# A change to a kernel

A Trainium2 kernel in Tile for eight cores. Each change is traced through the code before it is run; then its result is given, and at the end why.

## The inputs

From the reference program:

~~~python
kernel_name = 'mk_xattn_ffn_d1_seqx_r8_581a45'
~~~

The reference program's inputs, by name, type and shape, before any split over the cores:

~~~text
x: bfloat16 [16, 128, 256]
ctx_2048: bfloat16 [16, 128, 256]
L0_xattn_theta_w: bfloat16 [64, 128]
L0_xattn_theta_b: bfloat16 [64]
L0_xattn_phi_w: bfloat16 [64, 128]
L0_xattn_phi_b: bfloat16 [64]
L0_xattn_g_w: bfloat16 [64, 128]
L0_xattn_g_b: bfloat16 [64]
L0_xattn_ln_gamma: bfloat16 [64, 256]
L0_xattn_ln_beta: bfloat16 [64, 256]
L0_xattn_out_w: bfloat16 [128, 64]
L0_xattn_out_b: bfloat16 [128]
L0_ffn_Wg: bfloat16 [16, 256]
L0_ffn_W1: bfloat16 [16, 176, 256]
L0_ffn_W3: bfloat16 [16, 176, 256]
L0_ffn_W2: bfloat16 [16, 256, 176]
L0_ffn_Ws1: bfloat16 [352, 256]
L0_ffn_Ws3: bfloat16 [352, 256]
L0_ffn_Ws2: bfloat16 [256, 352]
~~~

## The kernel

This version passes the check below. Lines that stand in the diff are not repeated here, as marked.

~~~python
import concourse.bass as bass
import concourse.tile as tile
from concourse import mybir
from concourse.masks import make_identity
BF = mybir.dt.bfloat16
F32 = mybir.dt.float32
F32R = mybir.dt.float32r
# ... lines 8 to 392 stand in the diff
~~~

## The check

Each version is built for the chip and then run in the instruction-level simulator with its race detector on. The run must end, and the outputs must be finite and agree with the reference within bounds. A version can fail by a data race, a semaphore race, a deadlock, NaN or inf, wrong values, a read of memory that it has not written, or a refusal by the build. The simulator fills memory that was never written with NaN and refuses most reads of bytes that still belong to an earlier tile. Tile gives a tile its slot at its first write; tiles of one tag take their slots in the order in which the code first writes them, while other ready work may be reordered; a deadlock over slots is found when the kernel is built.

## Change 1, to the kernel above

~~~diff
--- before.py
+++ after.py
@@ -8,385 +8,437 @@
 ALU = mybir.AluOpType
 ACT = mybir.ActivationFunctionType
 AX = mybir.AxisListType
+ET = mybir.EngineType
 RG = [list(range(8))]
 EPS = 1e-5
 NE = 16
 INTER = 176
 SH = 352
+SHP = 384
 HALF = 8 * INTER
 def input_shard_spec():
     c8 = ("core_a", "core_b", "hbm")
     return {"x": (c8, None, None), "ctx_2048": (c8, None, None)}
 def kernel(tc, ins, outs):
     nc = tc.nc
-    out = outs[0]
     W = {k.replace("L0_", ""): v for k, v in ins.items()}
+    order = {ET.PE, ET.Activation, ET.DVE, ET.Pool, ET.SP}
     with tc.tile_pool(name="c", bufs=1) as cp, tc.tile_pool(name="w", bufs=2) as wp, tc.tile_pool(
         name="m", bufs=6
-    ) as mp, tc.tile_pool(name="ps", bufs=6, space=bass.MemoryType.PSUM) as pp, tc.tile_pool(
-        name="py", bufs=2, space=bass.MemoryType.PSUM
-    ) as yp:
-        def ps(shape, dt, name):
-            return pp.tile(shape, dt, name=name, tag="ps")
-        xt = cp.tile([128, 2, 256], BF, name="xt")
-        ct = cp.tile([128, 2, 256], BF, name="ct")
-        nc.sync.dma_start(out=xt[:], in_=W["x"].rearrange("b p t -> p b t"))
-        nc.scalar.dma_start(out=ct[:], in_=W["ctx_2048"].rearrange("b p t -> p b t"))
-        phT_b = cp.tile([128, 64], BF, name="phT_b")
-        thT_b = cp.tile([128, 64], BF, name="thT_b")
-        gT_b = cp.tile([128, 64], BF, name="gT_b")
-        nc.sync.dma_start_transpose(out=phT_b[:], in_=W["xattn_phi_w"][:, :])
-        nc.sync.dma_start_transpose(out=thT_b[:], in_=W["xattn_theta_w"][:, :])
-        nc.sync.dma_start_transpose(out=gT_b[:], in_=W["xattn_g_w"][:, :])
-        gb_bc = cp.tile([128, 64], BF, name="gb_bc")
-        thb = cp.tile([64, 1], BF, name="thb")
-        outb = cp.tile([128, 1], BF, name="outb")
-        ow_n = cp.tile([128, 64], BF, name="ow_n")
-        nc.gpsimd.dma_start(out=thb[:], in_=W["xattn_theta_b"][:].unsqueeze(1))
-        nc.gpsimd.dma_start(out=gb_bc[:], in_=W["xattn_g_b"][:].unsqueeze(0).to_broadcast([128, 64]))
-        nc.gpsimd.dma_start(out=outb[:], in_=W["xattn_out_b"][:].unsqueeze(1))
-        nc.gpsimd.dma_start(out=ow_n[:], in_=W["xattn_out_w"][:, :])
-        W2n = cp.tile([128, NE, 2, INTER], BF, name="W2n")
-        w2src = W["ffn_W2"].rearrange("e (p r) i -> p e (r i)", r=2)
+    ) as mp, tc.tile_pool(name="ps", bufs=8, space=bass.MemoryType.PSUM) as pp, tc.manual_schedule(engines=order):
+        body(nc, tc, W, outs[0], cp, wp, mp, pp)
+def body(nc, tc, W, out, cp, wp, mp, pp):
+    v, s, g, pe = nc.vector, nc.scalar, nc.gpsimd, nc.tensor
+    def ps(shape, dt, name):
+        return pp.tile(shape, dt, name=name, tag="ps")
+    xt = cp.tile([128, 2, 256], BF, name="xt")
+    ct = cp.tile([128, 2, 256], BF, name="ct")
+    nat = cp.tile([128, 3, 128], BF, name="nat")
+    v.memset(nat[64:128], 0.0)
+    thb = cp.tile([128, 1], BF, name="thb")
+    v.memset(thb[64:128], 0.0)
+    nc.sync.dma_start(out=xt[:], in_=W["x"].rearrange("b p t -> p b t"))
+    nc.scalar.dma_start(out=ct[:], in_=W["ctx_2048"].rearrange("b p t -> p b t"))
+    for i, n in enumerate(("theta_w", "phi_w", "g_w")):
+        nc.scalar.dma_start(out=nat[0:64, i], in_=W["xattn_" + n][:, :])
+    s.preload_act_table_set("natural_log_exp_and_others")
+    ident = cp.tile([128, 128], BF, name="ident")
+    make_identity(nc, ident[:])
+    gb_bc = cp.tile([128, 64], BF, name="gb_bc")
+    outb = cp.tile([128, 1], BF, name="outb")
+    ow_n = cp.tile([128, 64], BF, name="ow_n")
+    gam = cp.tile([64, 256], BF, name="gam")
+    bet = cp.tile([64, 256], BF, name="bet")
+    Wg_n = cp.tile([16, 256], BF, name="Wg_n")
+    g.dma_start(out=thb[0:64], in_=W["xattn_theta_b"][:].unsqueeze(1))
+    g.dma_start(out=gb_bc[:], in_=W["xattn_g_b"][:].unsqueeze(0).to_broadcast([128, 64]))
+    g.dma_start(out=ow_n[:], in_=W["xattn_out_w"][:, :])
+    g.dma_start(out=outb[:], in_=W["xattn_out_b"][:].unsqueeze(1))
+    g.dma_start(out=Wg_n[:], in_=W["ffn_Wg"][:, :])
+    g.dma_start(out=gam[:], in_=W["xattn_ln_gamma"][:, :])
+    g.dma_start(out=bet[:], in_=W["xattn_ln_beta"][:, :])
+    W2n = cp.tile([128, NE, 2, INTER], BF, name="W2n")
+    w2src = W["ffn_W2"].rearrange("e (p r) i -> p e (r i)", r=2)
+    for h in range(2):
+        s.dma_start(
+            out=W2n[:, 8 * h : 8 * h + 8].rearrange("p e r i -> p e (r i)"), in_=w2src[:, 8 * h : 8 * h + 8]
+        )
+    Ws2n = cp.tile([128, 2, SH], BF, name="Ws2n")
+    s.dma_start(out=Ws2n[:].rearrange("p r i -> p (r i)"), in_=W["ffn_Ws2"].rearrange("(p r) i -> p (r i)", r=2))
+    Ws1T = cp.tile([128, 2, SHP], BF, name="Ws1T")
+    Ws3T = cp.tile([128, 2, SHP], BF, name="Ws3T")
+    for t, n in ((Ws1T, "ffn_Ws1"), (Ws3T, "ffn_Ws3")):
+        v.memset(t[:, :, SH:SHP], 0.0)
+        nc.sync.dma_start_transpose(out=t[:, :, 0:SH], in_=W[n][:, :])
+    W1T = cp.tile([128, 2, NE * INTER], BF, name="W1T")
+    W3T = cp.tile([128, 2, NE * INTER], BF, name="W3T")
+    for h in range(2):
+        for t, n in ((W1T, "ffn_W1"), (W3T, "ffn_W3")):
+            nc.sync.dma_start_transpose(
+                out=t[:, :, h * HALF : (h + 1) * HALF],
+                in_=W[n].rearrange("e i d -> (e i) d")[h * HALF : (h + 1) * HALF, :],
+            )
+    epsb = cp.tile([128, 1], F32, name="epsb")
+    v.memset(epsb[:], EPS)
+    avg = cp.tile([128, 128], F32, name="avg")
+    v.memset(avg[:], 1.0 / 128.0)
+    gm8 = [cp.tile([128, 8], F32, name=f"gm8_{b}") for b in range(2)]
+    gx = [cp.tile([128, 2, 66], F32R, name=f"gx{b}") for b in range(2)]
+    for b in range(2):
+        v.memset(gm8[b][:], -1.0)
+        v.memset(gx[b][:, :, 64:66].bitcast(F32), 1.0)
+    identf = cp.tile([128, 128], F32, name="identf")
+    v.tensor_copy(identf[:], ident[:])
+    def rstd(var_ap, name, n, scale=1.0):
+        ln = wp.tile([128, n], F32, name=name + "_l")
+        s.activation(out=ln[:], in_=var_ap, func=ACT.Ln, bias=epsb[:], scale=scale)
+        r = wp.tile([128, n], F32, name=name + "_r")
+        s.activation(out=r[:], in_=ln[:], func=ACT.Exp, scale=-0.5)
+        return r
+    W2T = cp.tile([128, 22, 256], BF, name="W2T")
+    Ws2T = cp.tile([128, 3, 256], BF, name="Ws2T")
+    W2r = cp.tile([128, 2, NE, INTER], BF, name="W2r")
+    def w2_relay(q):
+        v.tensor_copy(W2r[:, :, 4 * q : 4 * q + 4].rearrange("p r e i -> p e r i"), W2n[:, 4 * q : 4 * q + 4])
+    def w2_chunk(h, j0):
+        nj = min(2, 11 - j0)
+        tp = ps([128, 2, 2, 128], BF, "w2p")
+        for jj in range(nj):
+            for r in range(2):
+                src = W2r[:, r, 8 * h : 8 * h + 8].rearrange("p e i -> p (e i)")[:, j0 + jj : HALF : 11]
+                pe.transpose(tp[:, jj, r], src, ident[:])
+        s.copy(
+            W2T[:, 11 * h + j0 : 11 * h + j0 + nj].rearrange("i j (p r) -> i j r p", r=2),
+            tp[:, 0:nj],
+        )
+    def ws2_chunk(j0, nj):
+        n = 128 if j0 == 0 else 96
+        tp = ps([128, 2, 2, 128], BF, "ws2p")
+        for jj in range(nj):
+            for r in range(2):
+                pe.transpose(tp[0:n, jj, r], Ws2n[:, r, 128 * (j0 + jj) : 128 * (j0 + jj) + n], ident[:])
+        s.copy(Ws2T[0:n, j0 : j0 + nj].rearrange("i j (p r) -> i j r p", r=2), tp[0:n, 0:nj])
+    fill = [lambda h=h, j=j: w2_chunk(h, j) for h in range(2) for j in range(0, 11, 2)]
+    fill += [lambda: ws2_chunk(0, 2), lambda: ws2_chunk(2, 1)]
+    def filler(n=1):
+        for _ in range(n):
+            if fill:
+                fill.pop(0)()
+    thbp = cp.tile([128, 1], F32, name="thbp")
+    thT = cp.tile([128, 128], BF, name="thT")
+    phT = cp.tile([128, 128], F32R, name="phT")
+    gT = cp.tile([128, 64], F32R, name="gT")
+    wtp = ps([128, 3, 128], BF, "wtp")
+    for i in range(3):
+        pe.transpose(wtp[:, i], nat[:, i], ident[:])
+    s.copy(thT[:], wtp[:, 0])
+    s.copy(phT[:], wtp[:, 1])
+    s.copy(gT[:], wtp[:, 2, 0:64])
+    st1 = cp.tile([128, 2, 6], F32, name="st1")
+    mv1 = cp.tile([128, 2, 2], F32, name="mv1")
+    S = [{}, {}]
+    for b in range(2):
+        v.bn_stats(out=st1[:, b], in_=xt[:, b])
+        v.bn_aggr(out=mv1[:, b], in_=st1[:, b])
+        S[b]["r1"] = rstd(mv1[:, b, 1:2], "ln1", 1)
+        if b == 0:
+            v.tensor_copy(thbp[:], thb[:])
+    xc = cp.tile([128, 2, 256], F32, name="xc")
+    g.tensor_tensor(out=xc[:], in0=xt[:], in1=ct[:], op=ALU.add)
+    g.tensor_scalar(out=xc[:], in0=xc[:], scalar1=outb[:], scalar2=None, op0=ALU.add)
+    def a_theta(b):
+        d = S[b]
+        thp = ps([128, 256], F32, "thp")
+        pe.matmul(thp[:], thT[:], ct[:, b], start=True, stop=True)
+        d["th"] = wp.tile([128, 256], F32R, name="th")
+        s.activation(out=d["th"][:], in_=thp[:], func=ACT.Identity, bias=thbp[:])
+    def a_xn(b):
+        d = S[b]
+        d["xn"] = wp.tile([128, 256], F32R, name="xn")
+        v.tensor_scalar(
+            out=d["xn"][:], in0=xt[:, b], scalar1=mv1[:, b, 0:1], scalar2=d["r1"][:], op0=ALU.subtract, op1=ALU.mult
+        )
+    def a_phi(b):
+        d = S[b]
+        php = ps([128, 256], F32, "php")
+        pe.matmul(php[:], phT[:], d["xn"][:], start=True, stop=True)
+        d["ph"] = wp.tile([128, 256], F32R, name="ph")
+        v.tensor_copy(d["ph"][:], php[:])
+        d["gp"] = ps([128, 2, 64], F32, "gp")
+        for k in range(2):
+            pe.matmul(d["gp"][:, k], d["xn"][:, k * 128 : k * 128 + 128], gT[:], start=True, stop=True)
+    def a_scores(b):
+        d = S[b]
+        sc = ps([128, 2, 256], F32, "sc")
+        for t in range(2):
+            pe.matmul(sc[:, t], d["th"][:, t * 128 : t * 128 + 128], d["ph"][:], start=True, stop=True)
+        d["negm"] = wp.tile([128, 2], BF, name="negm")
+        v.tensor_reduce(out=d["negm"][:], in_=sc[:], axis=AX.X, op=ALU.max, negate=True)
+        v.tensor_tensor(
+            out=gx[b][:, :, 0:64], in0=d["gp"][:], in1=gb_bc[:].unsqueeze(1).to_broadcast([128, 2, 64]), op=ALU.add
+        )
+        sT = d["sT"] = ps([128, 2, 256], F32, "sT")
+        for k in range(2):
+            pe.matmul(
+                sT[:, k], d["ph"][:, k * 128 : k * 128 + 128], d["th"][:], start=(k == 0), stop=False,
+                skip_group_check=True,
+            )
+    def a_exp(b):
+        d = S[b]
+        sT = d["sT"]
+        for k in range(2):
+            for t in range(2):
+                pe.matmul(
+                    sT[:, k, t * 128 : t * 128 + 128],
+                    d["negm"][:, t : t + 1].to_broadcast([128, 128]),
+                    ident[:],
+                    start=False,
+                    stop=(k == 1 and t == 1),
+                    skip_group_check=True,
+                )
+        d["ex"] = wp.tile([128, 2, 256], F32R, name="ex")
+        s.activation(out=d["ex"][:], in_=sT[:], func=ACT.Exp)
+    def a_tx(b):
+        d = S[b]
+        tp = ps([128, 2, 66], F32, "tp")
+        for t in range(2):
+            for k in range(2):
+                pe.matmul(
+                    tp[:, t], d["ex"][:, k, t * 128 : t * 128 + 128], gx[b][:, k], start=(k == 0), stop=(k == 1)
+                )
+        ri = wp.tile([128, 2], F32, name="ri")
+        v.reciprocal(ri[:], tp[:, :, 64])
+        tx = d["tx"] = wp.tile([128, 2, 64], F32, name="tx")
+        v.tensor_tensor(
+            out=tx[:], in0=tp[:, :, 0:64], in1=ri[:].unsqueeze(2).to_broadcast([128, 2, 64]), op=ALU.mult
+        )
+        d["hp"] = ps([64, 256], F32, "hp")
+        for t in range(2):
+            pe.transpose(d["hp"][:, t * 128 : t * 128 + 128], tx[:, t], identf[:])
+    def a_lnh(b):
+        d = S[b]
+        st = wp.tile([128, 6], F32, name="st")
+        mv = wp.tile([128, 2], F32, name="mv")
+        v.bn_stats(out=st[:], in_=d["tx"][:].rearrange("p a l -> p (a l)"))
+        v.bn_aggr(out=mv[:], in_=st[:])
+        v.scalar_tensor_tensor(
+            out=mv[:, 1:2], in0=mv[:, 0:1], scalar=mv[:, 0:1], in1=mv[:, 1:2], op0=ALU.mult, op1=ALU.add
+        )
+        d["mvp"] = ps([128, 2], F32, "mvp")
+        pe.matmul(d["mvp"][:], avg[:], mv[:], start=True, stop=True)
+    def a_lnh2(b):
+        d = S[b]
+        me = wp.tile([128, 2], F32, name="me")
+        v.tensor_copy(me[:], d["mvp"][:])
+        nv = wp.tile([128, 1], F32, name="nv")
+        v.scalar_tensor_tensor(
+            out=nv[:], in0=me[:, 0:1], scalar=me[:, 0:1], in1=me[:, 1:2], op0=ALU.mult, op1=ALU.subtract
+        )
+        rs = rstd(nv[:], "lnh", 1, scale=-1.0)
+        ha = wp.tile([64, 256], F32, name="ha")
+        v.scalar_tensor_tensor(
+            out=ha[:], in0=d["hp"][:], scalar=me[0:64, 0:1], in1=gam[:], op0=ALU.subtract, op1=ALU.mult
+        )
+        v.scalar_tensor_tensor(out=ha[:], in0=ha[:], scalar=rs[0:64], in1=bet[:], op0=ALU.mult, op1=ALU.add)
+        d["hr"] = wp.tile([64, 256], F32R, name="hr")
+        v.tensor_scalar(out=d["hr"][:], in0=ha[:], scalar1=0.0, scalar2=None, op0=ALU.max)
+    def a_x1(b):
+        d = S[b]
+        wt = ps([128, 256], F32, "wt")
+        pe.matmul(wt[:], owT[:], d["hr"][:], start=True, stop=True)
+        x1 = d["x1"] = cp.tile([128, 256], F32, name=f"x1_{b}")
+        v.tensor_tensor(out=x1[:], in0=wt[:], in1=xc[:, b], op=ALU.add)
+        s2 = wp.tile([128, 6], F32, name="s2")
+        m2 = d["m2"] = wp.tile([128, 2], F32, name="m2")
+        v.bn_stats(out=s2[:], in_=x1[:])
+        v.bn_aggr(out=m2[:], in_=s2[:])
+        d["r2"] = rstd(m2[:, 1:2], "ln2", 1)
+    def a_n2(b):
+        d = S[b]
+        n2 = wp.tile([128, 256], F32, name="n2")
+        v.tensor_scalar(
+            out=n2[:], in0=d["x1"][:], scalar1=d["m2"][:, 0:1], scalar2=d["r2"][:], op0=ALU.subtract, op1=ALU.mult
+        )
+        np_ = ps([128, 2, 128], F32, "np")
+        for k in range(2):
+            pe.transpose(np_[:, k], n2[:, k * 128 : k * 128 + 128], identf[:])
+        d["nr"] = wp.tile([128, 2, 128], F32R, name="nr")
+        s.copy(d["nr"][:], np_[:])
+        d["nb"] = cp.tile([128, 2, 128], BF, name=f"nb{b}")
+        v.tensor_copy(d["nb"][:], np_[:])
+    def r_logits(b):
+        d = S[b]
+        lg = ps([128, NE], F32, "lg")
+        for k in range(2):
+            pe.matmul(lg[:], d["nr"][:, k], WgT[:, k], start=(k == 0), stop=(k == 1))
+        nm = wp.tile([128, 1], F32, name="nm")
+        v.tensor_reduce(out=nm[:], in_=lg[:], axis=AX.X, op=ALU.max, negate=True)
+        e = d["e"] = wp.tile([128, NE], F32, name="e")
+        d["se"] = wp.tile([128, 1], F32, name="se")
+        s.activation(out=e[:], in_=lg[:], func=ACT.Exp, bias=nm[:], accum_out=d["se"][:])
+    def r_pick(b):
+        d = S[b]
+        e = d["e"]
+        g8 = gm8[b]
+        v.tensor_reduce(out=g8[:, 0:4], in_=e[:].rearrange("p (g m) -> p g m", g=4), axis=AX.X, op=ALU.max)
+        gt = wp.tile([128, 8], F32, name="gt")
+        v.max(out=gt[:], in_=g8[:])
+        mk = wp.tile([128, 4, 4], F32, name="mk")
+        v.scalar_tensor_tensor(
+            out=mk[:],
+            in0=g8[:, 0:4].unsqueeze(2).to_broadcast([128, 4, 4]),
+            scalar=gt[:, 1:2],
+            in1=e[:].rearrange("p (g m) -> p g m", g=4),
+            op0=ALU.is_ge,
+            op1=ALU.mult,
+        )
+        mk2 = mk[:].rearrange("p g m -> p (g m)")
+        t8 = wp.tile([128, 8], F32, name="t8")
+        v.max(out=t8[:], in_=mk2)
+        rse = wp.tile([128, 1], F32, name="rse")
+        v.reciprocal(rse[:], d["se"][:])
+        c0 = wp.tile([128, NE], F32, name="c0")
+        v.scalar_tensor_tensor(out=c0[:], in0=mk2, scalar=t8[:, 3:4], in1=mk2, op0=ALU.is_ge, op1=ALU.mult)
+        d["c1"] = wp.tile([128, NE, 16], BF, name="c1")
+        v.tensor_scalar(
+            out=d["c1"][:], in0=c0[:].unsqueeze(2).to_broadcast([128, NE, 16]), scalar1=rse[:], scalar2=None,
+            op0=ALU.mult,
+        )
+    def r_bcast(b):
+        d = S[b]
+        cb = ps([128, 2, 128], F32, "cb")
         for h in range(2):
-            nc.scalar.dma_start(
-                out=W2n[:, 8 * h : 8 * h + 8].rearrange("p e r i -> p e (r i)"), in_=w2src[:, 8 * h : 8 * h + 8]
+            pe.matmul(
+                cb[:, h], d["c1"][:, 8 * h : 8 * h + 8].rearrange("p e q -> p (e q)"), ident[:], start=True, stop=True
             )
-        Ws2n = cp.tile([128, 2, SH], BF, name="Ws2n")
-        nc.scalar.dma_start(
-            out=Ws2n[:].rearrange("p r i -> p (r i)"), in_=W["ffn_Ws2"].rearrange("(p r) i -> p (r i)", r=2)
-        )
-        gamT = cp.tile([128, 2, 64], BF, name="gamT")
-        betT = cp.tile([128, 2, 64], BF, name="betT")
-        WgT_b = cp.tile([128, 2, NE], BF, name="WgT_b")
-        nc.sync.dma_start_transpose(out=gamT[:], in_=W["xattn_ln_gamma"][:, :])
-        nc.sync.dma_start_transpose(out=betT[:], in_=W["xattn_ln_beta"][:, :])
-        nc.sync.dma_start_transpose(out=WgT_b[:], in_=W["ffn_Wg"][:, :])
-        SHP = 384
-        Ws1T = cp.tile([128, 2, SHP], BF, name="Ws1T")
-        Ws3T = cp.tile([128, 2, SHP], BF, name="Ws3T")
-        for t, n in ((Ws1T, "ffn_Ws1"), (Ws3T, "ffn_Ws3")):
-            nc.gpsimd.memset(t[:, :, SH:SHP], 0.0)
-            nc.sync.dma_start_transpose(out=t[:, :, 0:SH], in_=W[n][:, :])
-        W1T = cp.tile([128, 2, NE * INTER], BF, name="W1T")
-        W3T = cp.tile([128, 2, NE * INTER], BF, name="W3T")
-        for h in range(2):
-            for t, n in ((W1T, "ffn_W1"), (W3T, "ffn_W3")):
-                nc.sync.dma_start_transpose(
-                    out=t[:, :, h * HALF : (h + 1) * HALF],
-                    in_=W[n].rearrange("e i d -> (e i) d")[h * HALF : (h + 1) * HALF, :],
-                )
-        ident = cp.tile([128, 128], BF, name="ident")
-        make_identity(nc, ident[:])
-        identf = cp.tile([128, 128], F32, name="identf")
-        nc.gpsimd.tensor_copy(identf[:], ident[:])
-        mhalf = cp.tile([128, 2], F32, name="mhalf")
-        nc.gpsimd.memset(mhalf[:], -0.5)
-        avg = cp.tile([128, 128], F32, name="avg")
-        nc.gpsimd.memset(avg[:], 1.0 / 128.0)
-        gm8 = [cp.tile([128, 8], F32, name=f"gm8_{b}") for b in range(2)]
-        for t in gm8:
-            nc.gpsimd.memset(t[:], -1.0)
-        def rstd_of(var_ap, name, n):
-            ve = wp.tile([128, n], F32, name=name + "_ve")
-            nc.gpsimd.tensor_scalar(out=ve[:], in0=var_ap, scalar1=EPS, scalar2=None, op0=ALU.add)
-            r = wp.tile([128, n], F32, name=name + "_r")
-            nc.gpsimd.tensor_tensor(out=r[:], in0=ve[:], in1=mhalf[:, 0:n], op=ALU.pow)
-            return r
-        st1 = cp.tile([128, 2, 6], F32, name="st1")
-        mv1 = cp.tile([128, 2, 2], F32, name="mv1")
-        for b in range(2):
-            nc.vector.bn_stats(out=st1[:, b], in_=xt[:, b])
-            nc.vector.bn_aggr(out=mv1[:, b], in_=st1[:, b])
-        r1 = rstd_of(mv1[:, :, 1], "ln1", 2)
-        phT = cp.tile([128, 128], F32R, name="phT")
-        nc.gpsimd.memset(phT[:, 64:128].bitcast(F32), 0.0)
-        nc.vector.tensor_copy(phT[:, 0:64], phT_b[:])
-        gT = cp.tile([128, 64], F32R, name="gT")
-        nc.vector.tensor_copy(gT[:], gT_b[:])
-        thT = cp.tile([128, 128], BF, name="thT")
-        nc.gpsimd.memset(thT[:, 64:128], 0.0)
-        nc.gpsimd.tensor_copy(thT[:, 0:64], thT_b[:])
-        thbp = cp.tile([128, 1], F32, name="thbp")
-        nc.gpsimd.memset(thbp[:], 0.0)
-        nc.gpsimd.tensor_copy(thbp[0:64], thb[:])
-        WgT = cp.tile([128, 2, NE], F32R, name="WgT")
-        nc.gpsimd.tensor_copy(WgT[:], WgT_b[:])
-        owT = cp.tile([64, 128], F32R, name="owT")
-        owp = ps([64, 128], BF, "owp")
-        nc.tensor.transpose(owp[:], ow_n[:], ident[:])
-        nc.scalar.copy(owT[:], owp[:])
-        xc = cp.tile([128, 2, 256], F32, name="xc")
-        nc.gpsimd.tensor_tensor(out=xc[:], in0=xt[:], in1=ct[:], op=ALU.add)
-        nc.gpsimd.tensor_scalar(out=xc[:], in0=xc[:], scalar1=outb[:], scalar2=None, op0=ALU.add)
-        gx = []
-        for b in range(2):
-            t = cp.tile([128, 2, 66], F32R, name=f"gx{b}")
-            nc.gpsimd.memset(t[:, :, 64:66].bitcast(F32), 1.0)
-            gx.append(t)
-        x1s, xT = [], []
-        def attn(b):
-            xn = wp.tile([128, 256], F32R, name="xn")
-            nc.vector.tensor_scalar(
-                out=xn[:], in0=xt[:, b], scalar1=mv1[:, b, 0:1], scalar2=r1[:, b : b + 1], op0=ALU.subtract, op1=ALU.mult
-            )
-            thp = ps([128, 256], F32, "thp")
-            nc.tensor.matmul(thp[:], thT[:], ct[:, b], start=True, stop=True)
-            th = wp.tile([128, 256], F32R, name="th")
-            nc.scalar.activation(out=th[:], in_=thp[:], func=ACT.Identity, bias=thbp[:])
-            php = ps([128, 256], F32, "php")
-            nc.tensor.matmul(php[:], phT[:], xn[:], start=True, stop=True)
-            ph = wp.tile([128, 256], F32R, name="ph")
-            nc.vector.tensor_copy(ph[:], php[:])
-            gp = ps([128, 2, 64], F32, "gp")
-            for s in range(2):
-                nc.tensor.matmul(gp[:, s], xn[:, s * 128 : s * 128 + 128], gT[:], start=True, stop=True)
-            sc = ps([128, 2, 256], F32, "sc")
-            for t in range(2):
-                nc.tensor.matmul(sc[:, t], th[:, t * 128 : t * 128 + 128], ph[:], start=True, stop=True)
-            negm = wp.tile([128, 2], BF, name="negm")
-            nc.vector.tensor_reduce(out=negm[:], in_=sc[:], axis=AX.X, op=ALU.max, negate=True)
-            nc.vector.tensor_tensor(
-                out=gx[b][:, :, 0:64], in0=gp[:], in1=gb_bc[:].unsqueeze(1).to_broadcast([128, 2, 64]), op=ALU.add
-            )
-            sT = ps([128, 2, 256], F32, "sT")
-            for s in range(2):
-                nc.tensor.matmul(
-                    sT[:, s], ph[:, s * 128 : s * 128 + 128], th[:], start=(s == 0), stop=False, skip_group_check=True
-                )
-            for s in range(2):
-                for t in range(2):
-                    nc.tensor.matmul(
-                        sT[:, s, t * 128 : t * 128 + 128],
-                        negm[:, t : t + 1].to_broadcast([128, 128]),
-                        ident[:],
-                        start=False,
-                        stop=(s == 1 and t == 1),
-                        skip_group_check=True,
+        d["cw"] = cp.tile([128, 2, 128], BF, name=f"cw{b}")
+        v.tensor_copy(d["cw"][:], cb[:])
+    def lhs1(wt, k, tl):
+        kind, i = tl
+        if kind == "s":
+            return wt[:, k, 128 * i : 128 * i + 128]
+        h, j = divmod(i, 11)
+        return wt[:, k, h * HALF + j : (h + 1) * HALF : 11]
+    gs = [("s", 0), ("s", 1), ("s", 2)]
+    gr = [[("r", 11 * h + a + q) for q in range(n)] for h in range(2) for a, n in ((0, 4), (4, 4), (8, 3))]
+    def moe_l1(b, grp):
+        nb = S[b]["nb"]
+        p1 = ps([128, 4, 128], F32, "p1")
+        p3 = ps([128, 4, 128], F32, "p3")
+        for pt, wa, wb in ((p1, W1T, Ws1T), (p3, W3T, Ws3T)):
+            for q, tl in enumerate(grp):
+                for k in range(2):
+                    pe.matmul(
+                        pt[:, q], lhs1(wb if tl[0] == "s" else wa, k, tl), nb[:, k], start=(k == 0), stop=(k == 1)
                     )
-            ex = wp.tile([128, 2, 256], F32R, name="ex")
-            nc.scalar.activation(out=ex[:], in_=sT[:], func=ACT.Exp)
-            tp = ps([128, 2, 66], F32, "tp")
-            for t in range(2):
-                for s in range(2):
-                    nc.tensor.matmul(
-                        tp[:, t], ex[:, s, t * 128 : t * 128 + 128], gx[b][:, s], start=(s == 0), stop=(s == 1)
-                    )
-            ri = wp.tile([128, 2], F32, name="ri")
-            nc.vector.reciprocal(ri[:], tp[:, :, 64])
-            tx = wp.tile([128, 2, 64], F32, name="tx")
-            nc.vector.tensor_tensor(
-                out=tx[:], in0=tp[:, :, 0:64], in1=ri[:].unsqueeze(2).to_broadcast([128, 2, 64]), op=ALU.mult
-            )
-            st = wp.tile([128, 6], F32, name="st")
-            mv = wp.tile([128, 2], F32, name="mv")
-            nc.vector.bn_stats(out=st[:], in_=tx[:].rearrange("p a l -> p (a l)"))
-            nc.vector.bn_aggr(out=mv[:], in_=st[:])
-            nc.vector.scalar_tensor_tensor(
-                out=mv[:, 1:2], in0=mv[:, 0:1], scalar=mv[:, 0:1], in1=mv[:, 1:2], op0=ALU.mult, op1=ALU.add
-            )
-            mp_ = ps([128, 2], F32, "mvp")
-            nc.tensor.matmul(mp_[:], avg[:], mv[:], start=True, stop=True)
-            me = wp.tile([128, 2], F32, name="me")
-            nc.vector.tensor_copy(me[:], mp_[:])
-            msq = wp.tile([128, 1], F32, name="msq")
-            nc.vector.tensor_tensor(out=msq[:], in0=me[:, 0:1], in1=me[:, 0:1], op=ALU.mult)
-            vv = wp.tile([128, 1], F32, name="vv")
-            nc.vector.tensor_tensor(out=vv[:], in0=me[:, 1:2], in1=msq[:], op=ALU.subtract)
-            rs = rstd_of(vv[:], "lnh", 1)
-            ha = wp.tile([128, 2, 64], F32, name="ha")
-            nc.vector.scalar_tensor_tensor(
-                out=ha[:], in0=tx[:], scalar=me[:, 0:1], in1=gamT[:], op0=ALU.subtract, op1=ALU.mult
-            )
-            hb = wp.tile([128, 2, 64], F32, name="hb")
-            nc.vector.scalar_tensor_tensor(
-                out=hb[:], in0=ha[:], scalar=rs[:], in1=betT[:], op0=ALU.mult, op1=ALU.add
-            )
-            hp = ps([64, 256], F32, "hp")
-            for t in range(2):
-                nc.tensor.transpose(hp[:, t * 128 : t * 128 + 128], hb[:, t], identf[:])
-            hr = wp.tile([64, 256], F32R, name="hr")
-            nc.scalar.activation(out=hr[:], in_=hp[:], func=ACT.Relu)
-            wt = ps([128, 256], F32, "wt")
-            nc.tensor.matmul(wt[:], owT[:], hr[:], start=True, stop=True)
-            x1 = cp.tile([128, 256], F32, name=f"x1_{b}")
-            nc.vector.tensor_tensor(out=x1[:], in0=wt[:], in1=xc[:, b], op=ALU.add)
-            x1s.append(x1)
-            s2 = wp.tile([128, 6], F32, name="s2")
-            m2 = wp.tile([128, 2], F32, name="m2")
-            nc.vector.bn_stats(out=s2[:], in_=x1[:])
-            nc.vector.bn_aggr(out=m2[:], in_=s2[:])
-            r2 = rstd_of(m2[:, 1:2], "ln2", 1)
-            n2 = wp.tile([128, 256], F32, name="n2")
-            nc.vector.tensor_scalar(
-                out=n2[:], in0=x1[:], scalar1=m2[:, 0:1], scalar2=r2[:], op0=ALU.subtract, op1=ALU.mult
-            )
-            np_ = ps([128, 2, 128], F32, "np")
-            for k in range(2):
-                nc.tensor.transpose(np_[:, k], n2[:, k * 128 : k * 128 + 128], identf[:])
-            nb = cp.tile([128, 2, 128], BF, name=f"nb{b}")
-            nc.vector.tensor_copy(nb[:], np_[:])
-            nr = wp.tile([128, 2, 128], F32R, name="nr")
-            nc.scalar.copy(nr[:], np_[:])
-            xT.append((nb, nr))
-        cws = []
-        def router(b):
-            nr = xT[b][1]
-            lg = ps([128, NE], F32, "lg")
-            for k in range(2):
-                nc.tensor.matmul(lg[:], nr[:, k], WgT[:, k], start=(k == 0), stop=(k == 1))
-            nm = wp.tile([128, 1], F32, name="nm")
-            nc.vector.tensor_reduce(out=nm[:], in_=lg[:], axis=AX.X, op=ALU.max, negate=True)
-            e = wp.tile([128, NE], F32, name="e")
-            se = wp.tile([128, 1], F32, name="se")
-            nc.scalar.activation(out=e[:], in_=lg[:], func=ACT.Exp, bias=nm[:], accum_out=se[:])
-            rse = wp.tile([128, 1], F32, name="rse")
-            nc.vector.reciprocal(rse[:], se[:])
-            g8 = gm8[b]
-            nc.vector.tensor_reduce(
-                out=g8[:, 0:4], in_=e[:].rearrange("p (g m) -> p g m", g=4), axis=AX.X, op=ALU.max
-            )
-            gt = wp.tile([128, 8], F32, name="gt")
-            nc.vector.max(out=gt[:], in_=g8[:])
-            mk = wp.tile([128, 4, 4], F32, name="mk")
-            nc.vector.scalar_tensor_tensor(
-                out=mk[:],
-                in0=g8[:, 0:4].unsqueeze(2).to_broadcast([128, 4, 4]),
-                scalar=gt[:, 1:2],
-                in1=e[:].rearrange("p (g m) -> p g m", g=4),
-                op0=ALU.is_ge,
-                op1=ALU.mult,
-            )
-            mk2 = mk[:].rearrange("p g m -> p (g m)")
-            t8 = wp.tile([128, 8], F32, name="t8")
-            nc.vector.max(out=t8[:], in_=mk2)
-            c0 = wp.tile([128, NE], F32, name="c0")
-            nc.vector.scalar_tensor_tensor(
-                out=c0[:], in0=mk2, scalar=t8[:, 3:4], in1=mk2, op0=ALU.is_ge, op1=ALU.mult
-            )
-            c1 = wp.tile([128, NE, 16], BF, name="c1")
-            nc.vector.tensor_scalar(
-                out=c1[:], in0=c0[:].unsqueeze(2).to_broadcast([128, NE, 16]), scalar1=rse[:], scalar2=None, op0=ALU.mult
-            )
-            cb = ps([128, 2, 128], F32, "cb")
-            for h in range(2):
-                nc.tensor.matmul(
-                    cb[:, h],
-                    c1[:, 8 * h : 8 * h + 8].rearrange("p e q -> p (e q)"),
-                    ident[:],
-                    start=True,
-                    stop=True,
-                )
-            cw = cp.tile([128, 2, 128], BF, name=f"cw{b}")
-            nc.vector.tensor_copy(cw[:], cb[:])
-            cws.append(cw)
-        W2T = cp.tile([128, 22, 256], BF, name="W2T")
-        Ws2T = cp.tile([128, 3, 256], BF, name="Ws2T")
-        W2r = cp.tile([128, 2, NE, INTER], BF, name="W2r")
-        def w2_prep(h):
-            for e0 in range(8 * h, 8 * h + 8, 4):
-                nc.vector.tensor_copy(
-                    W2r[:, :, e0 : e0 + 4].rearrange("p r e i -> p e r i"), W2n[:, e0 : e0 + 4]
-                )
-            for j0 in range(0, 11, 2):
-                nj = min(2, 11 - j0)
-                tp = ps([128, 2, 256], BF, "w2p")
-                for jj in range(nj):
-                    j = j0 + jj
-                    for r in range(2):
-                        nc.tensor.transpose(
-                            tp[:, jj, r * 128 : r * 128 + 128],
-                            W2r[:, r, 8 * h : 8 * h + 8].rearrange("p e i -> p (e i)")[:, j : HALF : 11],
-                            ident[:],
-                        )
-                nc.scalar.copy(W2T[:, 11 * h + j0 : 11 * h + j0 + nj], tp[:, 0:nj])
-        def ws2_prep():
-            for j0, nj in ((0, 2), (2, 1)):
-                tp = ps([128, 2, 256], BF, "ws2p")
-                n = 128 if j0 == 0 else 96
-                for jj in range(nj):
-                    j = j0 + jj
-                    for r in range(2):
-                        nc.tensor.transpose(
-                            tp[0:n, jj, r * 128 : r * 128 + 128], Ws2n[:, r, 128 * j : 128 * j + n], ident[:]
-                        )
-                nc.scalar.copy(Ws2T[0:n, j0 : j0 + nj], tp[0:n, 0:nj])
-        def lhs1(wt, k, tl):
-            kind, i = tl
+        return p1, p3
+    def moe_act(b, grp, p1, p3):
+        n = len(grp)
+        sl = mp.tile([128, 4, 128], BF, name="sl")
+        s.activation(out=sl[:, 0:n], in_=p1[:, 0:n], func=ACT.Silu)
+        hm = mp.tile([128, 4, 128], BF, name="hm")
+        v.tensor_tensor(out=hm[:, 0:n], in0=sl[:, 0:n], in1=p3[:, 0:n], op=ALU.mult)
+        if grp[0][0] == "s":
+            return hm
+        hw = mp.tile([128, 4, 128], BF, name="hw")
+        half = grp[0][1] // 11
+        v.tensor_tensor(
+            out=hw[:, 0:n],
+            in0=hm[:, 0:n],
+            in1=S[b]["cw"][:, half].unsqueeze(1).to_broadcast([128, n, 128]),
+            op=ALU.mult,
+        )
+        return hw
+    def moe_l2(b, grp, hw):
+        d = S[b]
+        if "y" not in d:
+            d["y"], d["n"] = ps([128, 256], F32, "y"), 0
+        for q, (kind, i) in enumerate(grp):
             if kind == "s":
-                return wt[:, k, 128 * i : 128 * i + 128]
-            h, j = divmod(i, 11)
-            return wt[:, k, h * HALF + j : (h + 1) * HALF : 11]
-        groups = [[("s", 0), ("s", 1), ("s", 2)]]
-        for h in range(2):
-            for a, n in ((0, 4), (4, 4), (8, 3)):
-                groups.append([("r", 11 * h + a + q) for q in range(n)])
-        outs_sb = []
-        def moe(b):
-            nb = xT[b][0]
-            y = yp.tile([128, 256], F32, name="y", tag="y")
-            nmm = [0]
-            for gi, grp in enumerate(groups):
-                n = len(grp)
-                p1 = ps([128, 4, 128], F32, "p1")
-                p3 = ps([128, 4, 128], F32, "p3")
-                for pt, wa, wb in ((p1, W1T, Ws1T), (p3, W3T, Ws3T)):
-                    for q, tl in enumerate(grp):
-                        for k in range(2):
-                            nc.tensor.matmul(
-                                pt[:, q],
-                                lhs1(wb if tl[0] == "s" else wa, k, tl),
-                                nb[:, k],
-                                start=(k == 0),
-                                stop=(k == 1),
-                            )
-                sl = mp.tile([128, 4, 128], BF, name="sl")
-                nc.scalar.activation(out=sl[:, 0:n], in_=p1[:, 0:n], func=ACT.Silu)
-                hm = mp.tile([128, 4, 128], BF, name="hm")
-                nc.vector.tensor_tensor(out=hm[:, 0:n], in0=sl[:, 0:n], in1=p3[:, 0:n], op=ALU.mult)
-                if grp[0][0] == "r":
-                    hw = mp.tile([128, 4, 128], BF, name="hw")
-                    half = grp[0][1] // 11
-                    nc.vector.tensor_tensor(
-                        out=hw[:, 0:n],
-                        in0=hm[:, 0:n],
-                        in1=cws[b][:, half].unsqueeze(1).to_broadcast([128, n, 128]),
-                        op=ALU.mult,
-                    )
-                else:
-                    hw = hm
-                for q, tl in enumerate(grp):
-                    kind, i = tl
-                    if kind == "s":
-                        kk = 96 if i == 2 else 128
-                        l, r = hw[0:kk, q], Ws2T[0:kk, i]
-                    else:
-                        l, r = hw[:, q], W2T[:, i]
-                    nc.tensor.matmul(y[:], l, r, start=(nmm[0] == 0), stop=(nmm[0] == 24))
-                    nmm[0] += 1
-            o = cp.tile([128, 256], BF, name=f"o{b}")
-            nc.vector.tensor_tensor(
-                out=o[:].rearrange("t (p r) -> t p r", r=2),
-                in0=y[:].rearrange("t (r p) -> t p r", r=2),
-                in1=x1s[b][:].rearrange("t (p r) -> t p r", r=2),
-                op=ALU.add,
-            )
-            every = cp.tile([128, 8, 256], BF, name=f"every{b}")
-            nc.vector.tensor_copy(every[:, 0, 0:2], xT[0][0][:, 0, 0:2])
-            with tc.collective(replica_groups=RG, shared_outs=[every[:]], sems=1) as cc:
-                (recv,) = cc.sems
-                inc = cc.remote_dma_broadcast_einops(every[:], o[:], remote_sem=recv, repeat="R p f -> S p R f")
-                cc.wait_inc(recv, inc, acquire=[every[:]])
-            nc.sync.dma_start(
-                out=out.rearrange("(r two) p d -> two p r d", two=2)[b],
-                in_=every[:],
-            )
-        attn(0)
-        attn(1)
-        router(0)
-        router(1)
-        w2_prep(0)
-        w2_prep(1)
-        ws2_prep()
-        moe(0)
-        moe(1)
+                kk = 96 if i == 2 else 128
+                l, r = hw[0:kk, q], Ws2T[0:kk, i]
+            else:
+                l, r = hw[:, q], W2T[:, i]
+            pe.matmul(d["y"][:], l, r, start=(d["n"] == 0), stop=(d["n"] == 24))
+            d["n"] += 1
+    def finish(b):
+        d = S[b]
+        o = cp.tile([128, 256], BF, name=f"o{b}")
+        v.tensor_tensor(out=o[:], in0=d["y"][:], in1=d["x1"][:], op=ALU.add)
+        every = cp.tile([128, 8, 256], BF, name=f"every{b}")
+        v.tensor_copy(every[:, 0, 0:2], gate[:])
+        with tc.collective(replica_groups=RG, shared_outs=[every[:]], sems=1) as cc:
+            (recv,) = cc.sems
+            inc = cc.remote_dma_broadcast_einops(every[:], o[:], remote_sem=recv, repeat="R p f -> S p R f")
+            cc.wait_inc(recv, inc, acquire=[every[:]])
+        nc.sync.dma_start(out=out.rearrange("(r two) p d -> two p r d", two=2)[b], in_=every[:])
+    for b in range(2):
+        a_theta(b)
+    for b in range(2):
+        a_xn(b)
+        a_phi(b)
+    owT = cp.tile([64, 128], F32R, name="owT")
+    WgT = cp.tile([128, 2, NE], F32R, name="WgT")
+    owp = ps([64, 128], BF, "owp")
+    for b in range(2):
+        a_scores(b)
+    pe.transpose(owp[:], ow_n[:], ident[:])
+    s.copy(owT[:], owp[:])
+    wgp = ps([128, 2, NE], BF, "wgp")
+    for k in range(2):
+        pe.transpose(wgp[:, k], Wg_n[:, 128 * k : 128 * k + 128], ident[0:16, 0:16])
+    s.copy(WgT[:], wgp[:])
+    for b in range(2):
+        a_exp(b)
+    w2_relay(0)
+    w2_relay(1)
+    filler(2)
+    a_tx(0)
+    a_lnh(0)
+    a_tx(1)
+    filler(1)
+    a_lnh(1)
+    a_lnh2(0)
+    filler(1)
+    a_lnh2(1)
+    filler(1)
+    w2_relay(2)
+    a_x1(0)
+    filler(1)
+    w2_relay(3)
+    a_x1(1)
+    filler(1)
+    a_n2(0)
+    a_n2(1)
+    r_logits(0)
+    filler(1)
+    r_logits(1)
+    s.preload_act_table_set("silu_and_others")
+    r_pick(0)
+    r_pick(1)
+    units = [(0, gs), (0, gr[0]), (0, gr[1]), (1, gr[0]), (0, gr[2]), (1, gr[1]), (0, gr[3]), (1, gr[2])]
+    units += [(0, gr[4]), (1, gr[3]), (0, gr[5]), (1, gr[4]), (1, gr[5]), (1, gs)]
+    LAG = 2
+    gate = cp.tile([128, 2], BF, name="gate")
+    pend, done = [], {0: 0, 1: 0}
+    def drain_one():
+        b, grp, hw = pend.pop(0)
+        moe_l2(b, grp, hw)
+        done[b] += 1
+        if done[b] == 7:
+            finish(b)
+    for i, (b, grp) in enumerate(units):
+        p1, p3 = moe_l1(b, grp)
+        if i == 0:
+            r_bcast(0)
+        if i == 1:
+            r_bcast(1)
+        if grp is gr[3] and b == 0:
+            v.tensor_copy(gate[:], p3[:, 0, 0:2])
+        pend.append((b, grp, moe_act(b, grp, p1, p3)))
+        if i < 3:
+            filler(2)
+        if len(pend) > LAG:
+            drain_one()
+    while pend:
+        drain_one()
~~~

### Trace

1. Hunks in order.
 - Header: adds `ET` and `SHP = 384`. The PSUM pools become one `ps` pool with `bufs=8` (tag `ps`, was 6 plus 2 for `y`), everything under `tc.manual_schedule(engines=order)`.
 - Loads: theta, phi and g weights go to `nat` and through PE; gamma, beta and Wg load untransposed.
 - `rstd`: Pool `pow` becomes Ln then Exp on ScalarE, with table preloads.
 - W2 and Ws2 preparation: split into 14 `fill` closures; `W2T` columns are now interleaved.
 - Attention and router: cut into stages that alternate between the two batches; the layernorm is applied after the transpose.
 - MoE: `units`, `LAG = 2`, `pend`, a new `gate` tile, `finish(b)`.

2. Are the eight PSUM slots enough in program order? The largest tiles (`sc`, `sT`, `p1`, `p3`) are 2 KiB, one bank, so 8 tiles fill 16 KiB exactly. In attention, `gp` for both batches lives until each `a_scores`: at `a_scores(0)` gp0, gp1, sc and then sT0 make at most 4. Then sT0, sT1, `owp` and `wgp` add up to at most 4. `a_tx(0)` leaves hp0, `a_lnh(0)` mvp0; `a_tx(1)` adds tp and hp1, a filler adds one, then mvp1: at most 5. In the MoE part y0 and y1 live together with p1, p3 and one of cb or w2p: 5. No slot wait points to a later instruction. `owp` is taken early but first written after both `a_scores`; counting it from the call still stays under 8.

3. Can program order on every engine make a cycle? Each printed consumer comes after its producer. `owT`, `WgT` and `gate` are closure names bound before their first calls: `a_x1` and `r_logits` run after the copies into `owT` and `WgT`, and `finish` runs after `gate` exists. Per-batch `wp` tags have 2 slots and two tiles each; even if `rstd` tiles shared a tag by variable, at most two results are live (`r2` of both batches). `mp` has 6 slots against about 3 pending units.

4. Are the fillers done before use? `fill` holds 6 + 6 + 2 = 14. The calls before the units are 2,1,1,1,1,1,1 = 8, then `if i < 3: filler(2)` adds 6, giving 14. The first drain is at i=2, after that filler, and unit 0 (`gs`) reads `Ws2T`, written by items 13 and 14. Items 1–6 (h=0) need relays 0 and 1, which run first. Item 7 (h=1) is the filler after `a_x1(1)`, after `w2_relay(3)`. All W2T columns exist when unit 1 is drained at i=3.

5. Is the interleaved layout right? `w2src` puts row d = 2p+r at partition p, slot r. `W2T[...].rearrange("i j (p r) -> i j r p", r=2)` receives `tp[:, jj, r]` = [i, p], so column 2p+r holds d. Both sides have shape [128, nj, 2, 128]. `finish` then adds `y` and `x1` in natural order, replacing the former `(r p)` regrouping. Ws2 follows the same pattern, with n=96 for the last tile and `kk = 96` on reading.

6. New PE transposes. `nat[64:128]` is zeroed and the DMA fills 0:64, so no NaN enters; `thT` and `phT` columns 64:128 become zero, as the old memsets gave. `thb` is covered likewise, 0:64 by DMA and 64:128 by memset, before `thbp` reads it all. `Wg_n` is [16,128] against `ident[0:16, 0:16]`, giving [128,16]: K matches. Bf16 outputs have unit step and even runs (128, 96 input columns land on partitions, 16), so the Trainium skill's two-slot rule for transposes of 2-byte elements in PSUM puts each element at its own address.

7. Accumulation bits. `sT`: only k=0 has start, which clears the whole bank; k=1 overwrites on clear bits, and `a_exp` adds later. Matmuls issued between (owp, wgp, the other batch) are in other tiles, hence other banks. `y` takes 3 + 22 = 25 matmuls per batch, so `d["n"] == 24` is the last; y0 and y1 have separate banks although interleaved. In `p1`, each q group ends before the next starts.

8. Layernorm sign and shape. `nv` = mean² − E[x²] = −var; `rstd(..., scale=-1.0)` gives ln(var+eps), and Exp with −0.5 gives the inverse root. `hp[l, t*128+p]` meets `gam[l, s]` in natural order, the same pairing as the old transposed gamma. `me[0:64]` and `rs[0:64]` are legal because `avg` broadcasts the mean to all partitions. That op has one PSUM input only, and its SBUF operands start at partition 0.

9. `gate` and the exchange. Batch 0 units sit at indices 0,1,2,4,6,8,10. `grp is gr[3] and b == 0` holds at i=6, so `gate` is written there; unit 10 drains at i=12, the seventh, and calls `finish(0)`. `gate` reads p3 columns computed from W3T half 1, so it follows the final crossbar transposes; p1 before it on PE needed W1T half 1. That puts the local transposes ahead of the write of `every`. Could remote writes meet transposes? For this core's own sends, and for the peers' data, which wait for this core's ready signal, the chain to `every` orders it. `finish(1)` follows at the end, and every core runs the same order, sends before waits.

10. Same-bank readers: `np_` is read by ScalarE and VectorE, and `lg` likewise; each is one tile, ordered by Tile's bank tracking. `cw(0)` is written at i=0 before unit 1 uses it; `cw(1)` at i=1, before unit 3.

11. ScalarE tables: Ln and Exp share the preloaded set per the Trainium skill, and Silu starts after the last Exp. What `preload_act_table_set` and `manual_schedule` do inside the builder is not shown.

12. Weighing: no certain fault was found. The riskiest new accesses are the copy from `gate` into `every` ahead of the exchange, closed by `v.tensor_copy(gate[:], p3[:, 0, 0:2])` at i=6, and the shared eight banks, closed by the live count of 5. A residual risk lies in the collective under manual order. The forecast is a pass.

Verdict before the run: it passes the check (chance of passing: 75 in 100).

### Result

The version passed the check.

## Why change 1 passed

A near version produced NaN or inf:

~~~text
concourse.bass_interp.WorkerFailure: Worker process crashed during simulation: 1 (exit code 1), 2 (exit code 1), 3 (exit code 1), 4 (exit code 1), 5 (exit code 1), 6 (exit code 1), 7 (exit code 1), 8 (exit code 1)
Worker 1 raised bass_rust.NonfiniteError: w2p_391 has 32768 nan elements, 50%
(The other workers' errors are in this exception's `raised`, and on stderr.)
~~~

From that version to this one:

~~~diff
--- before.py
+++ after.py
@@ -406,8 +406,8 @@
     a_x1(0)
     filler(1)
+    w2_relay(3)
     a_x1(1)
     filler(1)
     a_n2(0)
-    w2_relay(3)
     a_n2(1)
     r_logits(0)
~~~

The order of `w2_relay(3)` against the fillers is the most fragile place. The fillers before `a_x1(1)` pop 2+1+1+1+1 = 6 closures, all h=0, so the one after `a_x1(1)` pops item 7, `w2_chunk(1, 0)`. It reads `W2r[:, r, 8 * h : 8 * h + 8]`, experts 8 to 15. Relay 2 writes 8 to 11 and relay 3 writes 12 to 15. Here `w2_relay(3)` stands before `a_x1(1)`, so all eight are written when item 7 reads.

In the near version relay 3 comes after `a_n2(0)`, behind that filler. A dependency exists only on writes that the code has already issued, so item 7 transposes never-written bytes, which the simulator fills with NaN. The step of 11 takes 176/11 = 16 columns per expert, so experts 12 to 15 supply 64 of 128. The `w2p` tile holds 128·2·2·128 = 65536 elements, and half is 32768, exactly the message's "32768 nan elements, 50%". The message names only `w2p_391`; the differing line and this count tie it to item 7. The deciding rule comes from the code's order and the check's NaN fill.

On a chip. No chip run of this version is shown, and a pass in the simulator leaves that open.

The trace in hindsight. The forecast was right. Step 4 decided it: item 7 "is the filler after `a_x1(1)`, after `w2_relay(3)`", though step 12 named the gate as riskiest instead. Step 2 is false in "and one of cb or w2p: 5": cb appears at i=0 and 1, and the last filler at i=2 precedes the first drain, which creates y0, so the MoE part holds at most 4 in program order. Step 6 is false in "`Wg_n` is [16,128]": the tile is [16, 256], and each transposed slice has 128 columns. Step 11 rests on builder calls not printed; the pass settles that doubt and step 12's about the collective for the simulator only.

To carry over. When preparation work is cut into queued closures popped at scattered points, count the pops to find which closure runs at each point, and check that every slice it reads was written earlier in program order.
